# Expert stage: two scatter-add semaphores by tile parity, with a per-tile table that lets neighbouring adds overlap

A Trainium2 kernel in raw Bass, reviewed for correctness before it was run.

## The reference

~~~python
import numpy as np
import jax
import jax.numpy as jnp
def _softmax(x, axis=-1):
    return jax.nn.softmax(x, axis=axis)
def _gelu(x):
    return jax.nn.gelu(x, approximate=True)
def _silu(x):
    return jax.nn.silu(x)
def _sigmoid(x):
    return jax.nn.sigmoid(x)
def _layernorm(x, axis=-1, eps=1e-05):
    m = jnp.mean(x, axis=axis, keepdims=True)
    v = jnp.var(x, axis=axis, keepdims=True)
    return (x - m) / jnp.sqrt(v + eps)
def _scatter_add(tgt, idx, src, axis=0):
    return tgt.at[idx].add(src)
def _segment_sum(src, seg, n):
    return jax.ops.segment_sum(src, seg, n)
kernel_name = 'mk_lm_tower_d1_tok_ids1024_r4_413bc0'
def setup_inputs(seed: int=0):
    np.random.seed(seed)
    _w = jnp.asarray
    def _rec_inputs():
        import jax
        import jax.numpy as jnp
        _rk = jax.random.key(seed)
        x = jax.random.randint(jax.random.fold_in(_rk, 1), (8, 512), 0, 500, jnp.int32)
        return x
    x = _rec_inputs()
    def _L0_tok_setup():
        import jax, jax.numpy as jnp
        import numpy as np
        DIM = 256
        MAX_SEQ_LEN = 500
        KERNEL = 31
        B, N = (32, 500)
        key = jax.random.key(seed)
        k1, k2, k3, k4 = jax.random.split(key, 4)
        x = jax.random.randint(k1, (B, N), 0, MAX_SEQ_LEN)
        embed_table = jax.random.normal(k2, (MAX_SEQ_LEN, DIM), dtype=jnp.float32)
        bound = 1.0 / np.sqrt(KERNEL)
        conv_w = jax.random.uniform(k3, (DIM, 1, KERNEL), minval=-bound, maxval=bound, dtype=jnp.float32)
        conv_b = jax.random.uniform(k4, (DIM,), minval=-bound, maxval=bound, dtype=jnp.float32)
        return {'x': x, 'embed_table': embed_table, 'conv_w': conv_w, 'conv_b': conv_b}
    _L0_tok_all = _L0_tok_setup()
    _L0_tok_in = {k: v for k, v in _L0_tok_all.items() if k in ('embed_table', 'conv_w', 'conv_b')}
    del _L0_tok_all
    def _L0_attn_setup():
        import jax, jax.numpy as jnp
        import numpy as np
        HEADS = 16
        DIM_HEAD = 64
        SCALE = DIM_HEAD ** (-0.5)
        key = jax.random.key(seed)
        k1, k2, k3 = jax.random.split(key, 3)
        B, N, D = (4, 2048, 256)
        inner = HEADS * DIM_HEAD
        x = jax.random.normal(k1, (B, N, D), dtype=jnp.float32)
        w_qkv = jax.random.normal(k2, (D, 3 * inner), dtype=jnp.float32) * D ** (-0.5)
        w_out = jax.random.normal(k3, (inner, D), dtype=jnp.float32) * inner ** (-0.5)
        b_out = jnp.zeros((D,), dtype=jnp.float32)
        return {'x': x, 'w_qkv': w_qkv, 'w_out': w_out, 'b_out': b_out}
    _L0_attn_all = _L0_attn_setup()
    _L0_attn_in = {k: v for k, v in _L0_attn_all.items() if k in ('w_qkv', 'w_out', 'b_out')}
    del _L0_attn_all
    def _L0_ffn_setup():
        import jax, jax.numpy as jnp
        import numpy as np
        N_EMBD = 256
        EXPERT_SIZES = [(4, 256), (4, 512)]
        TOP_K = 2
        B, S = (1, 512)
        WIDTHS = []
        for count, size in EXPERT_SIZES:
            WIDTHS += [size] * count
        OFFSETS = np.concatenate([[0], np.cumsum(WIDTHS)]).astype(np.int64)
        E = len(WIDTHS)
        TOTAL_W = int(OFFSETS[-1])
        MAX_W = max(WIDTHS)
        def _stack_experts(w1, w2):
            W1e, W2e = ([], [])
            for e in range(E):
                off, wd = (int(OFFSETS[e]), WIDTHS[e])
                pad = MAX_W - wd
                W1e.append(jnp.pad(w1[:, off:off + wd], ((0, 0), (0, pad))))
                W2e.append(jnp.pad(w2[off:off + wd, :], ((0, pad), (0, 0))))
            return (jnp.stack(W1e), jnp.stack(W2e))
        key = jax.random.key(seed)
        k1, k2, k3, k4 = jax.random.split(key, 4)
        x = jax.random.normal(k1, (B, S, N_EMBD), jnp.float32)
        router_w = jax.random.normal(k2, (E, N_EMBD), jnp.float32) * 0.02
        w1 = jax.random.truncated_normal(k3, -3.0, 3.0, (N_EMBD, TOTAL_W), jnp.float32) * 0.02
        w2 = jax.random.truncated_normal(k4, -3.0, 3.0, (TOTAL_W, N_EMBD), jnp.float32) * 0.02
        return {'x': x, 'router_w': router_w, 'w1': w1, 'w2': w2}
    _L0_ffn_all = _L0_ffn_setup()
    _L0_ffn_in = {k: v for k, v in _L0_ffn_all.items() if k in ('router_w', 'w1', 'w2')}
    del _L0_ffn_all
    return {'x': x, 'L0_tok_embed_table': _L0_tok_in['embed_table'], 'L0_tok_conv_w': _L0_tok_in['conv_w'], 'L0_tok_conv_b': _L0_tok_in['conv_b'], 'L0_attn_w_qkv': _L0_attn_in['w_qkv'], 'L0_attn_w_out': _L0_attn_in['w_out'], 'L0_attn_b_out': _L0_attn_in['b_out'], 'L0_ffn_router_w': _L0_ffn_in['router_w'], 'L0_ffn_w1': _L0_ffn_in['w1'], 'L0_ffn_w2': _L0_ffn_in['w2']}
def reference(x, L0_tok_embed_table, L0_tok_conv_w, L0_tok_conv_b, L0_attn_w_qkv, L0_attn_w_out, L0_attn_b_out, L0_ffn_router_w, L0_ffn_w1, L0_ffn_w2):
    import jax
    import jax.numpy as jnp
    def _L0_tok_ref(x, embed_table, conv_w, conv_b):
        import jax, jax.numpy as jnp
        import numpy as np
        DIM = 256
        MAX_SEQ_LEN = 500
        KERNEL = 31
        B, N = (32, 500)
        y = embed_table[x]
        y = jnp.transpose(y, (0, 2, 1))
        y = jax.lax.conv_general_dilated(y, conv_w, window_strides=(1,), padding='SAME', dimension_numbers=('NCH', 'OIH', 'NCH'), feature_group_count=DIM)
        y = y + conv_b[None, :, None]
        return jnp.transpose(y, (0, 2, 1))
    def _L0_attn_ref(x, w_qkv, w_out, b_out):
        import jax, jax.numpy as jnp
        import numpy as np
        HEADS = 16
        DIM_HEAD = 64
        SCALE = DIM_HEAD ** (-0.5)
        B, N, D = x.shape
        h, d = (HEADS, DIM_HEAD)
        qkv = x @ w_qkv
        q, k, v = jnp.split(qkv, 3, axis=-1)
        def to_heads(t):
            return t.reshape(B, N, h, d).transpose(0, 2, 1, 3).reshape(B * h, N, d)
        q, k, v = map(to_heads, (q, k, v))
        q = jax.nn.softmax(q * SCALE, axis=-1)
        k = jax.nn.softmax(k, axis=-2)
        context = jnp.einsum('bnd,bne->bde', q, k)
        out = jnp.einsum('bde,bnd->bne', context, v)
        out = out.reshape(B, h, N, d).transpose(0, 2, 1, 3).reshape(B, N, h * d)
        return out @ w_out + b_out
    def _L0_ffn_ref(x, router_w, w1, w2):
        import jax, jax.numpy as jnp
        import numpy as np
        N_EMBD = 256
        EXPERT_SIZES = [(4, 256), (4, 512)]
        TOP_K = 2
        B, S = (1, 512)
        WIDTHS = []
        for count, size in EXPERT_SIZES:
            WIDTHS += [size] * count
        OFFSETS = np.concatenate([[0], np.cumsum(WIDTHS)]).astype(np.int64)
        E = len(WIDTHS)
        TOTAL_W = int(OFFSETS[-1])
        MAX_W = max(WIDTHS)
        def _stack_experts(w1, w2):
            W1e, W2e = ([], [])
            for e in range(E):
                off, wd = (int(OFFSETS[e]), WIDTHS[e])
                pad = MAX_W - wd
                W1e.append(jnp.pad(w1[:, off:off + wd], ((0, 0), (0, pad))))
                W2e.append(jnp.pad(w2[off:off + wd, :], ((0, pad), (0, 0))))
            return (jnp.stack(W1e), jnp.stack(W2e))
        b, s, d = x.shape
        xf = x.reshape(-1, d)
        logits = xf @ router_w.T
        probs = jax.nn.sigmoid(logits.astype(jnp.float32))
        topw, sel = jax.lax.top_k(probs, TOP_K)
        topw = topw / (topw.sum(-1, keepdims=True) + 1e-20)
        topw = topw.astype(x.dtype)
        onehot = sel[:, :, None] == jnp.arange(E)[None, None, :]
        combine = jnp.sum(topw[:, :, None] * onehot, axis=1)
        W1e, W2e = _stack_experts(w1, w2)
        h = jnp.einsum('td,edw->tew', xf, W1e)
        h = jnp.square(jax.nn.relu(h))
        y = jnp.einsum('tew,ewd->ted', h, W2e)
        out = jnp.einsum('ted,te->td', y, combine)
        return out.reshape(b, s, d)
    h = _L0_tok_ref(x, L0_tok_embed_table, L0_tok_conv_w, L0_tok_conv_b)
    h = h + _L0_attn_ref(_layernorm(h, axis=-1), L0_attn_w_qkv, L0_attn_w_out, L0_attn_b_out)
    h = h + _L0_ffn_ref(_layernorm(h, axis=-1), L0_ffn_router_w, L0_ffn_w1, L0_ffn_w2)
    return h
_drawn_inputs = setup_inputs
def setup_inputs(seed=0):
    import zlib
    import numpy as np
    out = dict(_drawn_inputs(seed))
    spreads = {'L0_attn_b_out': (0.0, 0.1)}
    factors = {}
    for name, (base, spread) in spreads.items():
        noise = np.random.default_rng([zlib.crc32(name.encode()), seed]).standard_normal(out[name].shape)
        drawn = base * np.exp(spread * noise) if base else spread * noise
        out[name] = jnp.asarray(drawn.astype(out[name].dtype))
    for name, factor in factors.items():
        out[name] = (out[name] * factor).astype(out[name].dtype)
    return out
~~~

## The kernel before

This version passed the check below.

Parts that the change does not touch are left out, as marked.

~~~python
from contextlib import ExitStack
import concourse.bass as bass
from concourse import mybir
F32 = mybir.dt.float32
F32R = mybir.dt.float32r
BF16 = mybir.dt.bfloat16
I32 = mybir.dt.int32
U32 = mybir.dt.uint32
ALU = mybir.AluOpType
ACT = mybir.ActivationFunctionType
AX = mybir.AxisListType.X
P = 128
BATCHES, SEQ, DIM = 8, 512, 256
TOKENS = BATCHES * SEQ
TAPS = 31
PAD = TAPS // 2
HEADS, DH = 16, 64
INNER = HEADS * DH
SCALE = DH ** -0.5
EPS = 1e-5
BLK = 32
CG = P // BLK
NBLK = SEQ // BLK
GROUPS = DIM // CG
SETS = GROUPS // 4
WIN = 2 * BLK
WPAD = 96
KC = DIM // P
TT = SEQ // P
PAIRS = INNER // P
EXPERTS = 8
WIDTHS = [256] * 4 + [512] * 4
MAXW = 512
FC = MAXW // P
TOPK = 2
QROWS = TOKENS + P
FILLER_ROW = EXPERTS * QROWS
ROW = DIM + 2
TILES = 72
TABLE = TILES + 1
SLOTS = 6
TOTAL_W = sum(WIDTHS)
# ... lines 43 to 59 left out
def tower(nc, x, table, conv_w, conv_b, w_qkv, w_out, b_out, router_w, w1, w2, out):
    top = ExitStack()
    with top:
        bank = [top.enter_context(nc.psum_tensor(f"bank{i}", [P, 512], F32)) for i in range(8)]
        def sem(name):
            return top.enter_context(nc.semaphore(name))
        def sbuf(stack, name, shape, dt=F32):
            return stack.enter_context(nc.sbuf_tensor(name, shape, dt))
        taps_d = nc.dram_tensor("taps_d", [DIM, WPAD], F32).ap()
        h_d = nc.dram_tensor("h_d", [TOKENS, DIM], F32).ap()
        queue_d = nc.dram_tensor("queue_d", [FILLER_ROW + P, ROW], F32).ap()
# ... lines 71 to 87 left out
def convolve(nc, ctx, sem, bank, ident, x, table, conv_w, conv_b, w_qkv, w_out, b_out,
             taps_d, h_d, wqk_hi, wqk_lo, wv_t, wo, bo_all):
    def sbuf(name, shape, dt=F32):
        return ctx.enter_context(nc.sbuf_tensor(name, shape, dt))
# ... lines 92 to 121 left out
    with nc.Block() as block:
# ... lines 123 to 143 left out
        @block.gpsimd
        def _(pool):
            nc.gpsimd.memset(ident[:], 0.0).then_inc(ident_zero, 1)
            pool.wait_ge(ident_zero, 1)
            nc.gpsimd.affine_select(out=ident[:], in_=ident[:], compare_op=ALU.not_equal, fill=1.0, base=0,
                                    pattern=[[-1, P]], channel_multiplier=1).then_inc(ident_ready, 1)
            pool.wait_ge(ids_in, 16)
            for i in range(BLK):
                pool.indirect_dma_start(out=rows[:, i, :], out_offset=None, in_=table,
                                        in_offset=bass.IndirectOffsetOnAxis(ap=ids[:, i:i + 1].bitcast(U32), axis=0)
                                        ).then_inc(gathered, 16)
            for k in range(KC):
                pool.wait_ge(wqk_hi_ready, k + 1)
                nc.gpsimd.tensor_tensor(wqk_lo[:, k], wqk[:, k], wqk_hi[:, k].bitcast(F32), ALU.subtract
                                        ).then_inc(wqk_lo_ready, 1)
        @block.scalar
        def _(act):
            act.wait_ge(taps_out, 16)
            for i in range(1, BLK, 2):
                load_window(act, i, windows_act)
            def make_banded(q):
                if q >= 2:
                    act.wait_ge(conv_done, 4 * (q - 1))
                for c in range(CG):
                    last = nc.scalar.activation(banded[:, q % 2, :, :, c], windows[:, 16 * q:16 * q + 16, :],
                                                ACT.Copy, scale=same_ch[:, c:c + 1])
                last.then_inc(banded_ready, 1)
            act.wait_ge(windows_sp, 16 * (BLK // 2))
            act.wait_ge(windows_act, 16 * (BLK // 2))
            act.wait_ge(masks_ready, 3)
            make_banded(0)
            make_banded(1)
            act.wait_ge(wqk_in, 16)
            for k in range(KC):
                nc.scalar.activation(wqk_hi[:, k], wqk[:, k], ACT.Copy).then_inc(wqk_hi_ready, 1)
# ... lines 179 to 181 left out
        def _(dve):
# ... lines 183 to 187 left out
            nc.vector.tensor_reduce(same_ch[:], ident[:].rearrange("p (i c) -> p c i", c=CG), AX, ALU.add
                                    ).then_inc(masks_ready, 1)
            nc.vector.tensor_reduce(tail_rows[:], ident[:, 0:CG * PAD], AX, ALU.add).then_inc(masks_ready, 1)
            nc.vector.tensor_reduce(head_rows[:], ident[:, CG * PAD:P], AX, ALU.add).then_inc(masks_ready, 1)
            dve.wait_ge(masks_ready, 3)
            def take_turned(s):
# ... lines 194 to 200 left out
            def add_bias(s):
# ... lines 202 to 206 left out
                bias = cb_all[:].rearrange("p (c g) -> p g c", c=CG)[:, 4 * s:4 * s + 4].unsqueeze(2
                    ).to_broadcast([P, 4, BLK, CG])
                nc.vector.tensor_tensor(dst, src, bias, ALU.add).then_inc(conv_added, 1)
            take_turned(0)
            take_turned(1)
# ... lines 212 to 220 left out
        def _(pe):
            def turn(s):
                if s >= 4:
                    pe.wait_ge(turned_ready, s - 3)
# ... lines 225 to 258 left out
def attend(nc, ctx, sem, bank, ident, base, base0, router_w, h_d, queue_d, out,
           wqk_hi, wqk_lo, wv_t, wo, bo_all):
    def sbuf(name, shape, dt=F32):
        return ctx.enter_context(nc.sbuf_tensor(name, shape, dt))
# ... lines 263 to 328 left out
    QK_USES, Q_UNITS, TAIL_USES = 2 + 2 * TT + PAIRS, 2 * TT, 12
    LN_LINKS, Q_LINKS, BEST_LINKS, TAIL_LINKS = 1, 2 * Q_UNITS, 8, 17
# ... lines 331 to 334 left out
    def tail_bank(use):
        return bank[5 + use % 3]
    def steps(engine, step):
        b = [Batch(n, n % 2, n // 2) for n in range(BATCHES)]
        step(None, None, b[0], None)
# ... lines 340 to 347 left out
    with nc.Block() as block:
        @block.sync
        def _(sp):
            sp.dma_start(rw[:], router_w).then_inc(rw_in, 16)
            @unless_none
            def load(b):
                if not (b.is_first(2)):
                    sp.wait_ge(xn_ready, b.nth(1, -1))
# ... lines 356 to 360 left out
            def store(b):
                sp.wait_ge(res_added, b.nth(2, 2))
                sp.dma_start(out[bass.ds(b.n * SEQ, SEQ), :].rearrange("(t p) c -> p t c", p=P), res[:, b.par]
                             ).then_inc(stored[b.par], 16)
            def step(b, prev, nxt, old):
                load(nxt)
                store(prev)
# ... lines 368 to 370 left out
        @block.gpsimd
        def _(pool):
            nc.gpsimd.memset(minus_half[:], -0.5).then_inc(consts_pool, 1)
            nc.gpsimd.memset(before[:], 1.0).then_inc(consts_pool, 1)
# ... lines 375 to 382 left out
            nc.gpsimd.iota(token_no[:], [[P, TT]], base=0, channel_multiplier=1,
                           allow_small_or_imprecise_dtypes=True).then_inc(consts_pool, 1)
            pool.wait_ge(consts_pool, 8)
            nc.gpsimd.affine_select(out=before[:], in_=before[:], compare_op=ALU.is_gt, fill=0.0, base=0,
                                    pattern=[[1, P]], channel_multiplier=-1).then_inc(consts_pool, 1)
            @unless_none
            def residual(b):
                pool.wait_ge(loaded[b.par], (b.half + 1) * 16)
                if not (b.is_first(2)):
                    pool.wait_ge(stored[b.par], b.half * 16)
                    pool.wait_ge(row_ready, b.nth(1, -1))
                nc.gpsimd.tensor_tensor(res[:, b.par], h_in[:, b.par],
                                        bo_all[:].unsqueeze(1).to_broadcast([P, TT, DIM]), ALU.add
                                        ).then_inc(res_ready, 1)
            def root(b, mv, ve, r, ready, mid, done):
                wait_apart(pool, ready, b.nth(1, 1), pool_passed)
                nc.gpsimd.tensor_scalar(ve[:], mv[:, :, 1], EPS, None, ALU.add).then_inc(mid, 1)
                pool.wait_ge(mid, b.nth(1, 1))
                nc.gpsimd.tensor_tensor(r[:], ve[:], minus_half[:], ALU.pow).then_inc(done, 1)
            @unless_none
# ... lines 403 to 408 left out
            def q_norm(b, u):
                pool.wait_ge(q_inv_ready, b.nth(Q_UNITS, u + 1))
                v = q[:, b.par, u // 2, 512 * (u % 2):512 * (u % 2) + 512].rearrange("p (h d) -> p h d", d=DH)
                nc.gpsimd.tensor_tensor(v, v, q_inv[:, b.par, u].unsqueeze(2).to_broadcast([P, 8, DH]), ALU.mult
                                        ).then_inc(q_ready, 1)
            @unless_none
            def enqueue(b):
                wait_apart(pool, slots_ready, b.nth(1, 1), pool_passed)
                for c in range(TOPK):
                    for t in range(TT):
# ... lines 419 to 421 left out
                        ).then_inc(queued, 16)
            def step(b, prev, nxt, old):
                enqueue(old)
                q_norm(b, 0)
# ... lines 426 to 435 left out
            steps(pool, step)
            pool.wait_ge(queued, 16 * TOPK * TT * BATCHES)
        @block.scalar
        def _(act):
            def copy(dst, src, waits, done):
                for s, v in waits:
                    act.wait_ge(s, v)
                nc.scalar.activation(dst, src, ACT.Copy).then_inc(done, 1)
            @unless_none
# ... lines 445 to 447 left out
            def q_exps(b, u):
                act.wait_ge(q_shifted, b.nth(Q_UNITS, u + 1))
                v = q[:, b.par, u // 2, 512 * (u % 2):512 * (u % 2) + 512]
                nc.scalar.activation(v, v, ACT.Exp, scale=SCALE).then_inc(q_exp_ready, 1)
            @unless_none
            def k_exp(b, c):
                act.wait_ge(k_max_ready, b.nth(PAIRS, c + 1))
                if c >= 2 or not (b.is_first(1)):
                    act.wait_ge(k_psum, b.nth(PAIRS, c - 1))
                nc.scalar.activation(k_exps[:, c % 2], qk_bank(10 + c)[:], ACT.Exp, bias=k_negmax[:, c:c + 1],
                                     accum_out=k_sum[:, b.par, c:c + 1]).then_inc(k_exp_ready, 1)
# ... lines 459 to 474 left out
            def prob_exp(b):
                act.wait_ge(tail_psum, b.nth(TAIL_USES, 12))
                nc.scalar.activation(prob[:].rearrange("p t e -> p (t e)"), tail_bank(11)[:, 0:TT * EXPERTS],
                                     ACT.Exp, scale=-1.0).then_inc(prob_exp_ready, 1)
            def step(b, prev, nxt, old):
                q_exps(b, 0)
                q_exps(b, 1)
# ... lines 482 to 515 left out
        def _(dve):
# ... lines 517 to 519 left out
            dve.wait_ge(consts_pool, 9)
            def link(ins, chain, b, per, n, apart=False):
                ins.then_inc(chain, 1)
                if apart:
# ... lines 524 to 607 left out
            def ln2_apply(b):
# ... lines 609 to 611 left out
                for t in range(TT):
                    last = nc.vector.tensor_scalar(row[:, t, :, 0:DIM],
                                                   res[:, b.par, t].unsqueeze(1).to_broadcast([P, TOPK, DIM]),
                                                   mean_var2[:, t, 0:1], rstd2[:, t:t + 1], ALU.subtract, ALU.mult)
                last.then_inc(row_ready, 1)
            @unless_none
            def route_best(b):
                n = [2]
                def then(ins, apart=False):
                    n[0] += 1
                    link(ins, tail_chain, b, TAIL_LINKS, n[0], apart)
                dve.wait_ge(prob_exp_ready, b.nth(1, 1))
                then(nc.vector.tensor_scalar(prob[:], prob[:], 1.0, None, ALU.add))
                then(nc.vector.reciprocal(prob[:], prob[:]), apart=True)
                for t in range(TT):
                    last = nc.vector.max(best[:, t], prob[:, t])
                then(last, apart=True)
                for t in range(TT):
                    last = nc.vector.max_index(best_at[:, t], best[:, t], prob[:, t])
# ... lines 631 to 635 left out
                nc.vector.tensor_tensor(counted[:].rearrange("p (t e) -> p t e", t=TT), which[:, 0:TT],
                                        which[:, TT:2 * TT], ALU.add).then_inc(counted_ready, 1)
                assert n[0] == BEST_LINKS, n[0]
            @unless_none
            def route_slots(b):
                n = [BEST_LINKS]
                def then(ins, apart=False):
                    n[0] += 1
                    link(ins, tail_chain, b, TAIL_LINKS, n[0], apart)
                then(nc.vector.tensor_tensor(top_sum[:], best[:, :, 0], best[:, :, 1], ALU.add))
                then(nc.vector.tensor_scalar(top_sum[:], top_sum[:], 1e-20, None, ALU.add))
                then(nc.vector.reciprocal(top_sum[:], top_sum[:]))
                nc.vector.tensor_tensor(row[:, :, :, DIM], best[:, :, 0:TOPK],
                                        top_sum[:].unsqueeze(2).to_broadcast([P, TT, TOPK]), ALU.mult)
                then(nc.vector.tensor_copy(row[:].bitcast(I32)[:, :, :, DIM + 1],
                                           token_no[:].unsqueeze(2).to_broadcast([P, TT, TOPK])))
                then(nc.vector.tensor_scalar(token_no[:], token_no[:], float(SEQ), None, ALU.add))
                dve.wait_ge(rank_psum, b.nth(1, 1))
                rank = tail_bank(11)[:, 64:64 + (TT + 1) * EXPERTS].rearrange("p (t e) -> p t e", e=EXPERTS)
                then(nc.vector.tensor_tensor(place[:], rank[:, 0:TT], base[:].unsqueeze(1).to_broadcast(
                    [P, TT, EXPERTS]), ALU.add))
                then(nc.vector.tensor_tensor(base[:], rank[:, TT], base[:], ALU.add))
                for c in range(TOPK):
                    last = nc.vector.tensor_tensor(placed[:, TT * c:TT * c + TT], which[:, TT * c:TT * c + TT],
                                                   place[:], ALU.mult)
                then(last)
                then(nc.vector.tensor_reduce(slotf[:], placed[:], AX, ALU.add))
                nc.vector.tensor_copy(slot[:], slotf[:]).then_inc(slots_ready, 1)
                assert n[0] == TAIL_LINKS, n[0]
            def step(b, prev, nxt, old):
                q_shift(b, 0)
                q_shift(b, 1)
# ... lines 668 to 700 left out
                route_best(prev)
            steps(dve, step)
        @block.tensor
        def _(pe):
# ... lines 705 to 713 left out
            def qk_free(b, use):
                prev = use - 3
                if prev < 0:
                    if first(b):
                        return
                    pe.wait_ge(k_exp_ready, b.nth(PAIRS, prev + 1))
                elif prev < 2:
                    pe.wait_ge(xt_lo_ready, b.nth(KC, prev + 1))
                elif prev < 2 + Q_UNITS:
                    pe.wait_ge(q_shifted, b.nth(Q_UNITS, prev - 1))
                else:
                    pe.wait_ge(k_exp_ready, b.nth(PAIRS, prev - 9))
            TAIL_READS = [(ctx_ready, 2, 1), (ctx_ready, 2, 2), (g_ready, 4, 1), (g_ready, 4, 2),
                          (g_ready, 4, 3), (g_ready, 4, 4), (m_lo_ready, 1, 1), (res_added, 2, 1),
                          (res_added, 2, 2), (x2t_ready, 2, 1), (x2t_ready, 2, 2), (slots_ready, 1, 1)]
            def tail_free(b, use):
                prev = use - 3
                if prev < 0 and first(b):
                    return
                done, per, n = TAIL_READS[prev % TAIL_USES]
# ... lines 734 to 767 left out
            def k_turn(b, c):
                pe.wait_ge(k_exp_ready, b.nth(PAIRS, c + 1))
                if c >= 2 or not first(b):
                    pe.wait_ge(k_ready, b.nth(PAIRS, c - 1))
                for t in range(TT):
# ... lines 773 to 837 left out
            def ranks(b):
# ... lines 839 to 845 left out
                last.then_inc(rank_psum, 1)
            def step(b, prev, nxt, old):
                q_unit(b, 0)
                q_unit(b, 1)
# ... lines 850 to 870 left out
                k_turn(b, 2)
                k_unit(b, 5)
                k_turn(b, 3)
                x2_turn(prev)
                k_unit(b, 6)
                k_turn(b, 4)
                k_unit(b, 7)
                k_turn(b, 5)
                xt(nxt, 0)
                xt(nxt, 1)
                router(prev)
                k_turn(b, 6)
                k_turn(b, 7)
            steps(pe, step)
def experts(nc, ctx, sem, bank, ident, base, base0, w1, w2, queue_d, out):
    def sbuf(name, shape, dt=F32):
        return ctx.enter_context(nc.sbuf_tensor(name, shape, dt))
    w1_hi = sbuf("w1_hi", [P, KC, EXPERTS * MAXW], F32R)
    w1_lo = sbuf("w1_lo", [P, KC, EXPERTS * MAXW], F32R)
    w2_hi = sbuf("w2_hi", [P, EXPERTS * FC, DIM], F32R)
    w2_lo = sbuf("w2_lo", [P, EXPERTS * FC, DIM], F32R)
    raw = sbuf("raw", [P, 2, TOTAL_W])
    rows = sbuf("queue_rows", [P, SLOTS, ROW])
    x_hi = sbuf("x_hi", [P, 2, DIM], F32R)
    x_lo = sbuf("x_lo", [P, 2, DIM], F32R)
    relu = sbuf("relu", [P, 2, MAXW])
    act_w = sbuf("act_w", [P, 2, MAXW])
    a_hi = sbuf("a_hi", [P, 2, MAXW], F32R)
    a_lo = sbuf("a_lo", [P, 2, MAXW], F32R)
    y = sbuf("y", [P, 2, DIM])
    filler = sbuf("filler", [P, ROW])
    count = sbuf("count", [P, EXPERTS])
    count_i = sbuf("count_i", [P, EXPERTS], I32)
    tiles = sbuf("tiles", [P, EXPERTS])
    upto = sbuf("upto", [P, EXPERTS, EXPERTS])
    upto_tiles = sbuf("upto_tiles", [P, EXPERTS, EXPERTS])
    end = sbuf("end", [P, EXPERTS])
    end_i = sbuf("end_i", [P, EXPERTS], I32)
    tile_no = sbuf("tile_no", [1, TABLE])
    passed = sbuf("passed", [1, TABLE, EXPERTS])
    passed_tiles = sbuf("passed_tiles", [1, TABLE, EXPERTS])
    expert_f = sbuf("expert_f", [1, TABLE])
    start_f = sbuf("start_f", [1, TABLE])
    expert_of = sbuf("expert_of", [1, TABLE], I32)
    row_of = sbuf("row_of", [1, TABLE], I32)
    raw_in = [sem(f"raw_in{i}") for i in range(2)]
    rows_in = [sem(f"rows_in{i}") for i in range(SLOTS)]
    consts3, filler_ready, pads_zero, ends_ready, filled, table_chain, table_ready = (sem(n) for n in (
        "consts3", "filler_ready", "pads_zero", "ends_ready", "filled", "table_chain", "table_ready"))
    w_hi_ready, w_lo_ready, x_turned, x_hi_ready, x_lo_ready, up_done, relu_ready, act_ready = (sem(n) for n in (
        "w_hi_ready", "w_lo_ready", "x_turned", "x_hi_ready", "x_lo_ready", "up_done", "relu_ready", "act_ready"))
    act_turned, a_hi_ready, a_lo_ready, down_done, y_ready, added, pool_passed3 = (sem(n) for n in (
        "act_turned", "a_hi_ready", "a_lo_ready", "down_done", "y_ready", "added", "pool_passed3"))
    narrow = sum(w for w in WIDTHS if w < MAXW)
    NARROW = narrow // 256
    w1_v = w1.rearrange("(k p) n -> k p n", p=P)
    w2_v = w2.rearrange("(h c p) n -> h p c n", p=P, h=2)
    def piece(n, store1, store2):
        r = raw[:, n % 2]
        if n < KC:
            s = store1[:, n]
            return [(r[:, 0:narrow].rearrange("p (e w) -> p e w", w=256),
                     s[:, 0:NARROW * MAXW].rearrange("p (e w) -> p e w", w=MAXW)[:, :, 0:256]),
                    (r[:, narrow:], s[:, NARROW * MAXW:])]
        r = r.rearrange("p (c n) -> p c n", n=DIM)
        if n == KC:
            return [(r[:, 0:8].rearrange("p (e c) n -> p e (c n)", c=2),
                     store2[:, 0:NARROW * FC].rearrange("p (e c) n -> p e (c n)", c=FC)[:, :, 0:2 * DIM]),
                    (r[:, 8:12], store2[:, NARROW * FC:NARROW * FC + 4])]
        return [(r, store2[:, NARROW * FC + 4:])]
    def need(engine, s, value):
        if not isinstance(value, int) or value > 0:
            engine.wait_ge(s, value)
    with nc.Block() as block:
        @block.sync
        def _(sp):
            for n in range(4):
                if n >= 2:
                    sp.wait_ge(w_lo_ready, n - 1)
                dst = raw[:, n % 2] if n < KC else raw[:, n % 2].rearrange("p (c n) -> p c n", n=DIM)
                sp.dma_start(dst, w1_v[n] if n < KC else w2_v[n - KC]).then_inc(raw_in[n % 2], 16)
            sp.wait_ge(filler_ready, 1)
            sp.dma_start(out[TOKENS:TOKENS + P, :], filler[:, 0:DIM]).then_inc(filled, 16)
            sp.dma_start(queue_d[FILLER_ROW:FILLER_ROW + P, :], filler[:]).then_inc(filled, 16)
            sp.wait_ge(ends_ready, 1)
            for e in range(EXPERTS):
                at = sp.value_load(end_i[0:1, e:e + 1], min_val=0, max_val=FILLER_ROW)
                sp.dma_start(queue_d[bass.ds(at, P), :], filler[:]).then_inc(filled, 16)
            sp.wait_ge(table_ready, 1)
            sp.wait_ge(filled, 16 * (EXPERTS + 2))
            def load(j, u):
                at = sp.value_load(row_of[0:1, bass.ds(j, 1)], min_val=0, max_val=FILLER_ROW)
                need(sp, added, (j - SLOTS + 1) * 16)
                sp.dma_start(rows[:, u], queue_d[bass.ds(at, P), :]).then_inc(rows_in[u], 16)
            for j in range(SLOTS):
                load(j, j)
            with sp.Fori(1, TILES // SLOTS) as i:
                for u in range(SLOTS):
                    load(i * SLOTS + u, u)
            load(TILES, 0)
        @block.gpsimd
        def _(pool):
            nc.gpsimd.memset(filler[:], 0.0).then_inc(consts3, 1)
            nc.gpsimd.memset(upto[:], 1.0).then_inc(consts3, 1)
            nc.gpsimd.iota(tile_no[:], [[1, TABLE]], base=0, channel_multiplier=0,
                           allow_small_or_imprecise_dtypes=True).then_inc(consts3, 1)
            pool.wait_ge(consts3, 3)
            nc.gpsimd.affine_select(out=upto[:], in_=upto[:], compare_op=ALU.is_ge, fill=0.0, base=0,
                                    pattern=[[1, EXPERTS], [-1, EXPERTS]], channel_multiplier=0).then_inc(consts3, 1)
            nc.gpsimd.iota(filler[:].bitcast(I32)[:, DIM + 1:ROW], [[1, 1]], base=TOKENS, channel_multiplier=1
                           ).then_inc(filler_ready, 1)
            for w in (w1_hi, w1_lo):
                for k in range(KC):
                    pad = w[:, k].bitcast(F32)[:, 0:NARROW * MAXW].rearrange("p (e w) -> p e w", w=MAXW)
                    nc.gpsimd.memset(pad[:, :, 256:MAXW], 0.0).then_inc(pads_zero, 1)
            for w in (w2_hi, w2_lo):
                pad = w[:].bitcast(F32)[:, 0:NARROW * FC].rearrange("p (e c) n -> p e (c n)", c=FC)
                nc.gpsimd.memset(pad[:, :, 2 * DIM:], 0.0).then_inc(pads_zero, 1)
            def add(j, u):
                wait_apart(pool, y_ready, j + 1, pool_passed3)
                if not isinstance(j, int) or j > 0:
                    wait_apart(pool, added, j * 16, pool_passed3)
                pool.indirect_dma_start(
                    out=out, in_=y[:, u % 2, :], in_offset=None, compute_op=ALU.add,
                    out_offset=bass.IndirectOffsetOnAxis(ap=rows[:, u, DIM + 1:ROW].bitcast(U32), axis=0)
                ).then_inc(added, 16)
            for j in range(SLOTS):
                add(j, j)
            with pool.Fori(1, TILES // SLOTS) as i:
                for u in range(SLOTS):
                    add(i * SLOTS + u, u)
            pool.wait_ge(added, 16 * TILES)
        @block.scalar
        def _(act):
            for n in range(4):
                act.wait_ge(raw_in[n % 2], 16 * (n // 2 + 1))
                for src, dst in piece(n, w1_hi, w2_hi):
                    last = nc.scalar.activation(dst, src, ACT.Copy)
                last.then_inc(w_hi_ready, 1)
            def x_high(j, u):
                need(act, x_turned, j + 1)
                need(act, up_done, j - 1)
                nc.scalar.activation(x_hi[:, u % 2], bank[u % 2][:, 0:DIM], ACT.Copy).then_inc(x_hi_ready, 1)
            def take_relu(j, u):
                need(act, up_done, j + 1)
                need(act, act_ready, j - 1)
                nc.scalar.activation(relu[:, u % 2], bank[2 + u % 2][:], ACT.Relu).then_inc(relu_ready, 1)
            def act_high(j, u):
                need(act, act_turned, j + 1)
                need(act, down_done, j - 1)
                nc.scalar.activation(a_hi[:, u % 2], bank[4 + u % 2][:], ACT.Copy).then_inc(a_hi_ready, 1)
            def take_y(j, u):
                need(act, down_done, j + 1)
                need(act, added, (j - 1) * 16)
                nc.scalar.activation(y[:, u % 2], bank[6 + u % 2][:, 0:DIM], ACT.Copy).then_inc(y_ready, 1)
            def step(j, u):
                x_high(j + 1, u + 1)
                take_relu(j, u)
                if not isinstance(j, int) or j >= 1:
                    act_high(j - 1, u + 1)
                if not isinstance(j, int) or j >= 2:
                    take_y(j - 2, u)
            x_high(0, 0)
            for j in range(SLOTS):
                step(j, j)
            with act.Fori(1, TILES // SLOTS) as i:
                for u in range(SLOTS):
                    step(i * SLOTS + u, u)
            act_high(TILES - 1, 1)
            take_y(TILES - 2, 0)
            take_y(TILES - 1, 1)
        @block.vector
        def _(dve):
            n = [0]
            def link(ins):
                n[0] += 1
                ins.then_inc(table_chain, 1)
                dve.wait_ge(table_chain, n[0])
            link(nc.vector.tensor_copy(end_i[:], base[:]))
            link(nc.vector.tensor_tensor(count[:], base[:], base0[:], ALU.subtract))
            link(nc.vector.tensor_scalar(count[:], count[:], float(P - 1), None, ALU.add))
            link(nc.vector.tensor_copy(count_i[:], count[:]))
            nc.vector.tensor_scalar(count_i[:], count_i[:], 7, None, ALU.logical_shift_right).then_inc(ends_ready, 1)
            dve.wait_ge(ends_ready, 1)
            link(nc.vector.tensor_copy(tiles[:], count_i[:]))
            dve.wait_ge(consts3, 4)
            link(nc.vector.tensor_tensor(upto_tiles[:], upto[:], tiles[:].unsqueeze(1).to_broadcast(
                [P, EXPERTS, EXPERTS]), ALU.mult))
            link(nc.vector.tensor_reduce(end[:], upto_tiles[:], AX, ALU.add))
            full = [1, TABLE, EXPERTS]
            link(nc.vector.tensor_tensor(passed[:], end[0:1].unsqueeze(1).to_broadcast(full),
                                         tile_no[:].unsqueeze(2).to_broadcast(full), ALU.is_le))
            link(nc.vector.tensor_tensor(passed_tiles[:], passed[:], tiles[0:1].unsqueeze(1).to_broadcast(full),
                                         ALU.mult))
            nc.vector.tensor_reduce(expert_f[:], passed[:], AX, ALU.add)
            link(nc.vector.tensor_reduce(start_f[:], passed_tiles[:], AX, ALU.add))
            link(nc.vector.tensor_tensor(start_f[:], tile_no[:], start_f[:], ALU.subtract))
            link(nc.vector.tensor_scalar(start_f[:], start_f[:], float(P), None, ALU.mult))
            link(nc.vector.scalar_tensor_tensor(out=start_f[:], in0=expert_f[:], scalar=float(QROWS), in1=start_f[:],
                                                op0=ALU.mult, op1=ALU.add))
            link(nc.vector.tensor_scalar(row_of[:], start_f[:], float(FILLER_ROW), None, ALU.min))
            nc.vector.tensor_scalar(expert_of[:], expert_f[:], float(EXPERTS - 1), None, ALU.min
                                    ).then_inc(table_ready, 1)
            for m in range(4):
                dve.wait_ge(w_hi_ready, m + 1)
                for (src, dst), (_, hi) in zip(piece(m, w1_lo, w2_lo), piece(m, w1_hi, w2_hi)):
                    last = nc.vector.tensor_tensor(dst, src, hi.bitcast(F32), ALU.subtract)
                last.then_inc(w_lo_ready, 1)
            def x_low(j, u):
                need(dve, x_hi_ready, j + 1)
                nc.vector.tensor_tensor(x_lo[:, u % 2], bank[u % 2][:, 0:DIM], x_hi[:, u % 2].bitcast(F32),
                                        ALU.subtract).then_inc(x_lo_ready, 1)
            def square(j, u):
                need(dve, relu_ready, j + 1)
                need(dve, act_turned, j - 1)
                nc.vector.scalar_tensor_tensor(out=act_w[:, u % 2], in0=relu[:, u % 2],
                                               scalar=rows[:, u % SLOTS, DIM:DIM + 1], in1=relu[:, u % 2],
                                               op0=ALU.mult, op1=ALU.mult).then_inc(act_ready, 1)
            def act_low(j, u):
                need(dve, a_hi_ready, j + 1)
                nc.vector.tensor_tensor(a_lo[:, u % 2], bank[4 + u % 2][:], a_hi[:, u % 2].bitcast(F32),
                                        ALU.subtract).then_inc(a_lo_ready, 1)
            def step(j, u):
                x_low(j + 1, u + 1)
                square(j, u)
                if not isinstance(j, int) or j >= 1:
                    act_low(j - 1, u + 1)
            x_low(0, 0)
            for j in range(SLOTS):
                step(j, j)
            with dve.Fori(1, TILES // SLOTS) as i:
                for u in range(SLOTS):
                    step(i * SLOTS + u, u)
            act_low(TILES - 1, 1)
        @block.tensor
        def _(pe):
            def x_turn(j, u, slot, turn):
                need(pe, rows_in[slot], (turn + 1) * 16)
                need(pe, x_lo_ready, j - 1)
                for k in range(KC):
                    last = nc.tensor.transpose(bank[u % 2][:, P * k:P * k + P], rows[:, slot, P * k:P * k + P],
                                               ident[:])
                last.then_inc(x_turned, 1)
            def split_product(o, pairs, parts):
                n = 0
                for lh, ll, rh, rl in pairs:
                    for a, c in ((lh, rh), (lh, rl), (ll, rh)):
# ... lines 1118 to 1120 left out
            def up(j, u):
                e = pe.value_load(expert_of[0:1, bass.ds(j, 1)], min_val=0, max_val=EXPERTS - 1)
                need(pe, x_lo_ready, j + 1)
                need(pe, act_ready, j - 1)
                w = bass.ds(e * MAXW, MAXW)
                split_product(bank[2 + u % 2][:], [
                    (x_hi[:, u % 2, P * k:P * k + P], x_lo[:, u % 2, P * k:P * k + P], w1_hi[:, k, w], w1_lo[:, k, w])
                    for k in range(KC)], 3 * KC).then_inc(up_done, 1)
            def act_turn(j, u):
                need(pe, act_ready, j + 1)
                need(pe, a_lo_ready, j - 1)
                for f in range(FC):
                    last = nc.tensor.transpose(bank[4 + u % 2][:, P * f:P * f + P], act_w[:, u % 2, P * f:P * f + P],
                                               ident[:])
                last.then_inc(act_turned, 1)
            def down(j, u):
                e = pe.value_load(expert_of[0:1, bass.ds(j, 1)], min_val=0, max_val=EXPERTS - 1)
                need(pe, a_lo_ready, j + 1)
                need(pe, y_ready, j - 1)
                hi, lo = (w[:].rearrange("p c n -> p (c n)") for w in (w2_hi, w2_lo))
                at = [bass.ds(e * (FC * DIM) + f * DIM, DIM) for f in range(FC)]
                split_product(bank[6 + u % 2][:, 0:DIM], [
                    (a_hi[:, u % 2, P * f:P * f + P], a_lo[:, u % 2, P * f:P * f + P], hi[:, at[f]], lo[:, at[f]])
                    for f in range(FC)], 3 * FC).then_inc(down_done, 1)
            def step(j, u, turn):
                up(j, u)
                x_turn(j + 1, u + 1, (u + 1) % SLOTS, turn + (u + 1) // SLOTS)
                if not isinstance(j, int) or j >= 1:
                    act_turn(j - 1, u + 1)
                if not isinstance(j, int) or j >= 2:
                    down(j - 2, u)
            x_turn(0, 0, 0, 0)
            pe.wait_ge(table_ready, 1)
            pe.wait_ge(w_lo_ready, 4)
            pe.wait_ge(pads_zero, 6)
            for j in range(SLOTS):
                step(j, j, 0)
            with pe.Fori(1, TILES // SLOTS) as i:
                for u in range(SLOTS):
                    step(i * SLOTS + u, u, i)
            act_turn(TILES - 1, 1)
            down(TILES - 2, 0)
            down(TILES - 1, 1)
_INS = ['x', 'L0_tok_embed_table', 'L0_tok_conv_w', 'L0_tok_conv_b', 'L0_attn_w_qkv', 'L0_attn_w_out',
        'L0_attn_b_out', 'L0_ffn_router_w', 'L0_ffn_w1', 'L0_ffn_w2']
def kernel(**inputs):
# ... lines 1167 to 1171 left out
    for name in _INS:
# ... lines 1173 to 1177 left out
        args.append(nc.dram_tensor(f"in_{name}", a.shape, mybir.dt.from_np(a.dtype), kind="ExternalInput").ap())
    out = nc.dram_tensor("out", (TOKENS + P, DIM), F32, kind="ExternalOutput").ap()
# ... lines 1180 to 1183 left out
~~~

## The change

The expert stage used to run every accumulating scatter into `out` strictly after the one before it. Consecutive tiles of one expert hold different tokens, so their adds touch different rows and need not wait for each other. The change splits `added` into two semaphores by tile parity and builds a table `apart` that holds 16 where a tile's expert differs from its predecessor's, or where the tile has no rows, and 0 elsewhere. The pool engine adds that entry to its wait, so at most two adds are in flight, one per semaphore, and only when their rows are disjoint.

~~~diff
--- before.py
+++ after.py
@@ -912,16 +912,20 @@
     expert_f = sbuf("expert_f", [1, TABLE])
     start_f = sbuf("start_f", [1, TABLE])
     expert_of = sbuf("expert_of", [1, TABLE], I32)
     row_of = sbuf("row_of", [1, TABLE], I32)
+    differs = sbuf("differs", [1, TABLE])
+    no_rows = sbuf("no_rows", [1, TABLE])
+    apart = sbuf("apart", [1, TABLE], I32)
     raw_in = [sem(f"raw_in{i}") for i in range(2)]
     rows_in = [sem(f"rows_in{i}") for i in range(SLOTS)]
     consts3, filler_ready, pads_zero, ends_ready, filled, table_chain, table_ready = (sem(n) for n in (
         "consts3", "filler_ready", "pads_zero", "ends_ready", "filled", "table_chain", "table_ready"))
     w_hi_ready, w_lo_ready, x_turned, x_hi_ready, x_lo_ready, up_done, relu_ready, act_ready = (sem(n) for n in (
         "w_hi_ready", "w_lo_ready", "x_turned", "x_hi_ready", "x_lo_ready", "up_done", "relu_ready", "act_ready"))
-    act_turned, a_hi_ready, a_lo_ready, down_done, y_ready, added, pool_passed3 = (sem(n) for n in (
-        "act_turned", "a_hi_ready", "a_lo_ready", "down_done", "y_ready", "added", "pool_passed3"))
+    act_turned, a_hi_ready, a_lo_ready, down_done, y_ready, pool_passed3 = (sem(n) for n in (
+        "act_turned", "a_hi_ready", "a_lo_ready", "down_done", "y_ready", "pool_passed3"))
+    added = [sem(f"added{i}") for i in range(2)]
     narrow = sum(w for w in WIDTHS if w < MAXW)
     NARROW = narrow // 256
     w1_v = w1.rearrange("(k p) n -> k p n", p=P)
     w2_v = w2.rearrange("(h c p) n -> h p c n", p=P, h=2)
@@ -957,18 +961,19 @@
                 at = sp.value_load(end_i[0:1, e:e + 1], min_val=0, max_val=FILLER_ROW)
                 sp.dma_start(queue_d[bass.ds(at, P), :], filler[:]).then_inc(filled, 16)
             sp.wait_ge(table_ready, 1)
             sp.wait_ge(filled, 16 * (EXPERTS + 2))
-            def load(j, u):
+            def load(j, u, turn):
                 at = sp.value_load(row_of[0:1, bass.ds(j, 1)], min_val=0, max_val=FILLER_ROW)
-                need(sp, added, (j - SLOTS + 1) * 16)
+                if turn is not None:
+                    sp.wait_ge(added[u % 2], (turn * (SLOTS // 2) + u // 2 + 1) * 16)
                 sp.dma_start(rows[:, u], queue_d[bass.ds(at, P), :]).then_inc(rows_in[u], 16)
             for j in range(SLOTS):
-                load(j, j)
+                load(j, j, None)
             with sp.Fori(1, TILES // SLOTS) as i:
                 for u in range(SLOTS):
-                    load(i * SLOTS + u, u)
-            load(TILES, 0)
+                    load(i * SLOTS + u, u, i - 1)
+            load(TILES, 0, TILES // SLOTS - 1)
         @block.gpsimd
         def _(pool):
             nc.gpsimd.memset(filler[:], 0.0).then_inc(consts3, 1)
             nc.gpsimd.memset(upto[:], 1.0).then_inc(consts3, 1)
@@ -985,22 +990,29 @@
                     nc.gpsimd.memset(pad[:, :, 256:MAXW], 0.0).then_inc(pads_zero, 1)
             for w in (w2_hi, w2_lo):
                 pad = w[:].bitcast(F32)[:, 0:NARROW * FC].rearrange("p (e c) n -> p e (c n)", c=FC)
                 nc.gpsimd.memset(pad[:, :, 2 * DIM:], 0.0).then_inc(pads_zero, 1)
-            def add(j, u):
+            def add(j, u, pair):
                 wait_apart(pool, y_ready, j + 1, pool_passed3)
-                if not isinstance(j, int) or j > 0:
-                    wait_apart(pool, added, j * 16, pool_passed3)
+                if not isinstance(j, int) or j >= 2:
+                    wait_apart(pool, added[u % 2], pair * 16, pool_passed3)
+                if isinstance(j, int) and 1 <= j <= 2:
+                    wait_apart(pool, added[1 - u % 2], 16, pool_passed3)
+                elif not isinstance(j, int) or j > 2:
+                    differs16 = pool.value_load(apart[0:1, bass.ds(j, 1)], min_val=0, max_val=16)
+                    wait_apart(pool, added[1 - u % 2], (pair + u % 2 - 1) * 16 + differs16, pool_passed3)
                 pool.indirect_dma_start(
                     out=out, in_=y[:, u % 2, :], in_offset=None, compute_op=ALU.add,
                     out_offset=bass.IndirectOffsetOnAxis(ap=rows[:, u, DIM + 1:ROW].bitcast(U32), axis=0)
-                ).then_inc(added, 16)
+                ).then_inc(added[u % 2], 16)
+            pool.wait_ge(table_ready, 1)
             for j in range(SLOTS):
-                add(j, j)
+                add(j, j, j // 2)
             with pool.Fori(1, TILES // SLOTS) as i:
                 for u in range(SLOTS):
-                    add(i * SLOTS + u, u)
-            pool.wait_ge(added, 16 * TILES)
+                    add(i * SLOTS + u, u, i * (SLOTS // 2) + u // 2)
+            for s in added:
+                pool.wait_ge(s, 16 * TILES // 2)
         @block.scalar
         def _(act):
             for n in range(4):
                 act.wait_ge(raw_in[n % 2], 16 * (n // 2 + 1))
@@ -1018,28 +1030,28 @@
             def act_high(j, u):
                 need(act, act_turned, j + 1)
                 need(act, down_done, j - 1)
                 nc.scalar.activation(a_hi[:, u % 2], bank[4 + u % 2][:], ACT.Copy).then_inc(a_hi_ready, 1)
-            def take_y(j, u):
+            def take_y(j, u, pair):
                 need(act, down_done, j + 1)
-                need(act, added, (j - 1) * 16)
+                need(act, added[u % 2], pair * 16)
                 nc.scalar.activation(y[:, u % 2], bank[6 + u % 2][:, 0:DIM], ACT.Copy).then_inc(y_ready, 1)
-            def step(j, u):
+            def step(j, u, pair):
                 x_high(j + 1, u + 1)
                 take_relu(j, u)
                 if not isinstance(j, int) or j >= 1:
                     act_high(j - 1, u + 1)
                 if not isinstance(j, int) or j >= 2:
-                    take_y(j - 2, u)
+                    take_y(j - 2, u, pair - 1)
             x_high(0, 0)
             for j in range(SLOTS):
-                step(j, j)
+                step(j, j, j // 2)
             with act.Fori(1, TILES // SLOTS) as i:
                 for u in range(SLOTS):
-                    step(i * SLOTS + u, u)
+                    step(i * SLOTS + u, u, i * (SLOTS // 2) + u // 2)
             act_high(TILES - 1, 1)
-            take_y(TILES - 2, 0)
-            take_y(TILES - 1, 1)
+            take_y(TILES - 2, 0, TILES // 2 - 1)
+            take_y(TILES - 1, 1, TILES // 2 - 1)
         @block.vector
         def _(dve):
             n = [0]
             def link(ins):
@@ -1068,8 +1080,13 @@
             link(nc.vector.tensor_scalar(start_f[:], start_f[:], float(P), None, ALU.mult))
             link(nc.vector.scalar_tensor_tensor(out=start_f[:], in0=expert_f[:], scalar=float(QROWS), in1=start_f[:],
                                                 op0=ALU.mult, op1=ALU.add))
             link(nc.vector.tensor_scalar(row_of[:], start_f[:], float(FILLER_ROW), None, ALU.min))
+            nc.vector.tensor_scalar(no_rows[:], expert_f[:], float(EXPERTS), None, ALU.is_ge)
+            nc.vector.tensor_copy(differs[:], no_rows[:])
+            link(nc.vector.tensor_tensor(differs[:, 1:], expert_f[:, 1:], expert_f[:, 0:TABLE - 1], ALU.not_equal))
+            link(nc.vector.tensor_tensor(differs[:], differs[:], no_rows[:], ALU.max))
+            nc.vector.tensor_scalar(apart[:], differs[:], 16.0, None, ALU.mult)
             nc.vector.tensor_scalar(expert_of[:], expert_f[:], float(EXPERTS - 1), None, ALU.min
                                     ).then_inc(table_ready, 1)
             for m in range(4):
                 dve.wait_ge(w_hi_ready, m + 1)
~~~

## The check

The check is the build for the chip, then a run in the instruction-level simulator with its race detector on. The run must end, and the outputs must be finite and agree with the reference within bounds. The ways it can end:

A. it passes
B. a data race: two accesses to the same memory (SBUF, PSUM or DRAM) that nothing orders, a PSUM bank conflict among them
C. a semaphore race: a wait that different increments can meet, or an increment or clear that is not ordered with a wait and can change what the wait sees
D. deadlock or hang: instructions wait on each other for ever, whether the build finds the cycle, the simulator stops, or the run times out
E. NaN or inf turns up in an output or on the way
F. wrong values: finite, but they differ from the reference by more than the check allows
G. a read of memory that was never written or still holds another tile's data, or an access out of bounds
H. the build refuses the kernel: no space, an operand or instruction that the hardware rules do not allow, or a check of the builder such as low-precision accumulation
I. the chip stops the program with an error

## The review, before the run

**Counts on the two semaphores.** Tile j has `pair` = j//2 earlier tiles of its own parity, so `pair * 16` waits for j-2. The other parity has pair + u%2 earlier tiles. The wait `(pair + u % 2 - 1) * 16 + differs16` therefore reaches j-1 when the entry is 16 and j-3 when it is 0.
- j=3: `added[0]` ≥ 16 or 32, which is tile 0 or tile 2. Correct.
- j=4: `added[1]` ≥ 16 or 32, which is tile 1 or tile 3. Correct.
- j=1 and j=2 wait unconditionally for 16 on the other semaphore.
- Each semaphore has at most one DMA in flight, so no wait can be met by a mixture of increments.
- The end waits for 16·36 on each, and 36 tiles per parity is right.

**Reuse of `y`.** `take_y(j - 2, u, pair - 1)` waits for all earlier adds of that parity. For tile 70 that is 35·16, and the even tiles 0 to 68 number 35. Safe.

**Reuse of `rows`.** A load of tile 6i+u waits for (3(i-1) + u//2 + 1)·16, which is exactly tile j-6. The last call, `load(TILES, 0, 11)`, waits for 34·16, which is tile 66. Safe.

**Overlapping adds in `out`.** Within one expert every token appears once. Filler tokens appear only in that expert's last tile. Tiles with no rows all hit the filler rows, but `no_rows` forces their wait. The adds that overlap have disjoint rows. `enqueue` already shows no wait between its scatters into `queue_d` in the loops visible, so exact disjointness is probably enough for the detector. A coarse view of accumulating scatters remains a small risk.

**`apart` to the pool.** The write of `apart` carries no increment, but the later `expert_of` instruction on the same engine signals `table_ready`. The kernel already relies on a later completion covering an earlier one, as with `expert_f`. Pool waits for `table_ready` only after it has signalled `consts3`, so no cycle appears.

**The table chain on the vector engine.** This deserves the least trust. The old code passes each producer through `link`, which increments `table_chain` and waits, even between plain elementwise steps on `start_f`. The new lines begin:

`nc.vector.tensor_scalar(no_rows[:], expert_f[:], ...)`
`nc.vector.tensor_copy(differs[:], no_rows[:])`
`link(nc.vector.tensor_tensor(differs[:, 1:], ...))`

- The copy reads all 73 elements of `no_rows` directly after the instruction that writes them, with no semaphore between. That is a read-after-write on one engine.
- The third line writes `differs[:, 1:]` over 72 of the elements the copy has just written, also with no wait. That is a write-after-write.
- The first `link` comes after both. It covers the later `max`, but not these two pairs.

The Trainium skill's VectorE page says that the drain between Vector instructions does not make a same-engine read-after-write safe, and that a semaphore between the two does. Program order is therefore not an order the detector should accept. The kernel's own waits, such as `pool.wait_ge(ident_zero, 1)` between two pool instructions on `ident`, say the same.

The numerical harm would be nil. After the third line only `differs[0]` keeps the copied value, and no add reads `apart[0]`. In-order simulation would give right values, so a failure would be the race report itself.

**Other points.** The three new rows cost under 1 KiB per partition, and by the sizes shown the stage stays below the usable SBUF. Values are small integers, exact in fp32. `value_load` is already used on other engines. An int plus a runtime value inside a wait is a slight build risk.

Chances: A 16%, B 74%, C 3%, D 2%, E 0%, F 1%, G 1%, H 3%, I 0%.

Forecast: B

## The result

The version failed with a data race.

~~~text
RaceCondition: Single-core race (core 0)
READ(no_rows) without proper synchronization with prior op WRITE(no_rows) which is DVE instruction #897, but this READ is only synchronized with DVE instructions through #896.
Prior Instruction I-4792 : DVE TensorScalarPtr wait:S[table_chain]>=14 out=[dt.float32@no_rows_set:[[73, 1], [1, 73]]] in=[dt.float32@expert_f_set:[[73, 1], [1, 73]], 8] op0=AluOpType.is_ge reverse0=False op1=AluOpType.bypass reverse1=False apply_transpose=False is_tensor_scalar_addr=False is_scalar_tensor_tensor=False is_tensor_tensor_scan=False negate_second_output=False 
Current Instruction I-4793 : DVE TensorCopy out=[dt.float32@differs_set:[[73, 1], [1, 73]]] in=[dt.float32@no_rows_set:[[73, 1], [1, 73]]] 
~~~

## The repair

A later version passed the same check. Against the failing version:

~~~diff
--- before.py
+++ after.py
@@ -1075,23 +1075,23 @@
             link(nc.vector.tensor_tensor(passed_tiles[:], passed[:], tiles[0:1].unsqueeze(1).to_broadcast(full),
                                          ALU.mult))
             nc.vector.tensor_reduce(expert_f[:], passed[:], AX, ALU.add)
             link(nc.vector.tensor_reduce(start_f[:], passed_tiles[:], AX, ALU.add))
             link(nc.vector.tensor_tensor(start_f[:], tile_no[:], start_f[:], ALU.subtract))
             link(nc.vector.tensor_scalar(start_f[:], start_f[:], float(P), None, ALU.mult))
             link(nc.vector.scalar_tensor_tensor(out=start_f[:], in0=expert_f[:], scalar=float(QROWS), in1=start_f[:],
                                                 op0=ALU.mult, op1=ALU.add))
             link(nc.vector.tensor_scalar(row_of[:], start_f[:], float(FILLER_ROW), None, ALU.min))
-            nc.vector.tensor_scalar(no_rows[:], expert_f[:], float(EXPERTS), None, ALU.is_ge)
-            nc.vector.tensor_copy(differs[:], no_rows[:])
+            link(nc.vector.tensor_scalar(no_rows[:], expert_f[:], float(EXPERTS), None, ALU.is_ge))
+            link(nc.vector.tensor_copy(differs[:], no_rows[:]))
             link(nc.vector.tensor_tensor(differs[:, 1:], expert_f[:, 1:], expert_f[:, 0:TABLE - 1], ALU.not_equal))
             link(nc.vector.tensor_tensor(differs[:], differs[:], no_rows[:], ALU.max))
-            nc.vector.tensor_scalar(apart[:], differs[:], 16.0, None, ALU.mult)
+            link(nc.vector.tensor_scalar(apart[:], differs[:], 16.0, None, ALU.mult))
             nc.vector.tensor_scalar(expert_of[:], expert_f[:], float(EXPERTS - 1), None, ALU.min
                                     ).then_inc(table_ready, 1)
             for m in range(4):
                 dve.wait_ge(w_hi_ready, m + 1)
                 for (src, dst), (_, hi) in zip(piece(m, w1_lo, w2_lo), piece(m, w1_hi, w2_hi)):
                     last = nc.vector.tensor_tensor(dst, src, hi.bitcast(F32), ALU.subtract)
                 last.then_inc(w_lo_ready, 1)
             def x_low(j, u):
                 need(dve, x_hi_ready, j + 1)
~~~

## Why

**The fault.** Two of the new lines on the vector engine start a chain of dependent instructions without a wait:

`nc.vector.tensor_scalar(no_rows[:], expert_f[:], float(EXPERTS), None, ALU.is_ge)`
`nc.vector.tensor_copy(differs[:], no_rows[:])`

The second reads all of `no_rows` directly after the first writes it. Neither passes through `link`, which increments `table_chain` and then waits for the new count. Both run on one engine, so only program order stands between them.

**How the message arises.** Counting the `link` calls in code order:
- four up to `count_i` (the shift after it signals `ends_ready` and has its own wait);
- `tiles` is 5, `upto_tiles` 6, `end` 7, `passed` 8, `passed_tiles` 9;
- the reduction into `start_f` is 10, and the three steps on it are 11 to 13;
- `row_of` is 14.

The last wait before the new code is therefore `table_chain` ≥ 14, which the tool prints on the write of `no_rows`: `wait:S[table_chain]>=14`. In the detector's account that wait covers every DVE instruction up to and including `row_of`. The message gives `no_rows` as instruction #897 and says that the copy is "only synchronized with DVE instructions through #896". This fits `row_of` being #896, the instruction written just before. The read has no proof that #897 has finished.

**A second pair behind it.** The next line writes `differs[:, 1:]`, 72 of the 73 elements the copy has just written, again with no wait between. The run ended at the first report, so it does not show whether this pair would also be reported.

**The repair.**
- `link` around `no_rows` orders the reported pair. The increment sits on the writer, and the copy is issued only after the wait for it.
- `link` around the copy orders the overlapping writes to `differs`.
- `link` around `apart` concerns neither pair. In the failing version `apart` is followed by `expert_of`, whose completion signals `table_ready`, and the pool engine waits for that. The message itself speaks of an engine being synchronized "through" an instruction. The earlier passing version already let a later `link` cover the unlinked reduction into `expert_f`. Both suggest that this third `link` was not needed for the check. A version without it was not run.

The first two links are a cure, since they add real completion waits. They do not merely hide the access from the checker.

**What has nothing to do with the failure.** The semaphores by parity, the waits in `load`, `take_y` and `add`, and the overlapping scatters are the same in the failing and the repaired version. The repaired version passed, so these parts hold under the check.

**Not settled.** The repair adds three links at once. The evidence does not show whether the first alone would pass, or whether the checker treats the two writes to `differs` as a race.

## On a chip

The hazard is real: the Trainium skill's VectorE page reports stale same-engine reads on trn2 with no semaphore between, including a copy that sees the previous instruction's last columns stale. By the code, a stale copy would do little here, since elements 1 to 72 of `differs` are overwritten, the later maximum reads `no_rows` after a `link`, and no add reads `apart[0]`. Should the copy's writes land after the `not_equal` writes, needed waits between adds could be dropped and updates lost, but nothing shown says whether that ordering can occur.

## The review in hindsight

The review chose the right letter and the very pair the tool reported. The deciding step was "The copy reads all 73 elements of `no_rows` directly after the instruction that writes them, with no semaphore between", set against the `link` habit of the lines above.

It closed the parity counts and the reuse of `y` and `rows` with numbers. The later passing version, which leaves those parts alone, bears that out.

There are two small flaws. "The numerical harm would be nil" holds for the stale read, but it takes for granted that the two unordered writes to `differs` land in program order, which is the very order the review says the detector should not accept. "The old code passes each producer through `link`" is slightly too broad: the reduction into `expert_f` is unlinked and is covered by the next `link`.

## What to carry to other kernels

When instructions are added to a hand-synchronised chain on the vector engine, check for each one that a completion wait or an explicit drain separates it from the writer of every operand it reads and from an earlier write to the bytes it overwrites. Program order on the vector engine is not such a wait: the race detector rejected it here between a write and the read after it, and the Trainium skill's VectorE page measures stale reads from it. In this vector-engine chain the check let a wait placed later cover earlier instructions for later readers, as with `expert_f`, but such a wait does nothing for pairs that come before it. This does not carry over to DMAs in general: on the sync and scalar queues, the completion of a later one that uses fewer SDMA engines than an earlier one does not show that the earlier one has landed.
